# A change to a kernel

A Trainium2 kernel in Tile. Each change is traced through the code before it is run; then its result is given, and at the end why.

## The kernel

This version passes the check below. Parts that the changes do not touch are left out, as marked.

~~~python
from contextlib import ExitStack
import concourse.bass as bass
import concourse.tile as tile
from concourse import mybir
from concourse.masks import make_identity
from concourse._compat import with_exitstack
F32 = mybir.dt.float32
BF = mybir.dt.bfloat16
I32 = mybir.dt.int32
AF = mybir.ActivationFunctionType
ALU = mybir.AluOpType
AX = mybir.AxisListType
PSUM = bass.MemoryType.PSUM
DRAM = bass.MemoryType.DRAM
EPS = 1e-5
def split_edges(n_edges):
    for p in range(128, 0, -1):
        if n_edges % p == 0:
            return p, n_edges // p
@with_exitstack
def general_path(
    ctx: ExitStack,
# ... lines 23 to 34 left out
):
    nc = tc.nc
    P = 128
    N, D = x.shape
    E, A = edge_attr.shape
    L, R = weights.shape[:2]
    NT = (N + P - 1) // P
    NP = NT * P
    K = R * NP
    HI = K // P
    NLAST = N - (NT - 1) * P
    EP, ET = split_edges(E)
    S = P - 1
    T = 4 * ((E // S + 1 + 3) // 4)
    ROWS = T * S + 1
    A1 = A + 1
    W = A + 3
    PAD = float(K + 1)
    DC = D // P
    NB = (R + 1) * DC
    const = ctx.enter_context(tc.tile_pool(name="const", bufs=1))
    dram = ctx.enter_context(tc.tile_pool(name="dram", bufs=1, space=DRAM))
    table = dram.tile([ROWS, W], F32, name="table")
    attr_t = dram.tile([A1, T * P], F32, name="attr_t")
    sums = dram.tile([K, D], F32, name="sums")
    x_mid = [dram.tile([N, D], F32, name=f"x_mid{l}") for l in range(L - 1)]
    def unordered(ins, group, reason):
        tc.declare_no_dep(ins.ins, group=group, reason=reason)
        tc.add_to_no_dep_group(group, ins.ins)
    def after_all(ins, earlier):
        for e in earlier:
            tc.add_manual_dep(ins.ins, e.ins.name, mybir.DependencyInfo(
                mybir.DependencyClass.Sync, mybir.DependencyReason.DATA))
    ident = const.tile([P, P], F32, name="ident")
    make_identity(nc, ident)
    ident_b = const.tile([P, P], BF, name="ident_b")
    nc.vector.tensor_copy(ident_b, ident)
    iota_f = const.tile([P, P], F32, name="iota_f")
    nc.gpsimd.iota(iota_f, pattern=[[1, P]], base=0, channel_multiplier=0,
                   allow_small_or_imprecise_dtypes=True)
    rel = const.tile([P, P], F32, name="rel")
    nc.gpsimd.iota(rel, pattern=[[1, P]], base=0, channel_multiplier=-1,
                   allow_small_or_imprecise_dtypes=True)
    row_f = const.tile([P, 1], F32, name="row_f")
    nc.gpsimd.iota(row_f, pattern=[[1, 1]], base=0, channel_multiplier=1,
                   allow_small_or_imprecise_dtypes=True)
    before = const.tile([P, P], F32, name="before")
    nc.vector.tensor_scalar(before, rel, 0.0, None, op0=ALU.is_gt)
    after = const.tile([P, P], F32, name="after")
    nc.vector.tensor_scalar(after, rel, 0.0, None, op0=ALU.is_lt)
    shift = const.tile([P, P], F32, name="shift")
    nc.vector.tensor_scalar(shift, rel, 1.0, None, op0=ALU.is_equal)
    ones = const.tile([P, P], F32, name="ones")
    nc.vector.memset(ones, 1.0)
    b_sb = const.tile([1, L, D], F32, name="b_sb")
    nc.scalar.dma_start(b_sb, biases[None, :, :])
    ew_sb = const.tile([A1, D], F32, name="ew_sb")
    nc.scalar.dma_start(ew_sb[:A, :], edge_w)
    nc.scalar.dma_start(ew_sb[A:A1, :], edge_b[None, :])
    x0 = const.tile([P, NT, D], F32, name="x0")
# ... lines 95 to 99 left out
    inv = const.tile([P, HI], F32, name="inv")
    src_i = const.tile([P, T], I32, name="src_i")
    seg = const.tile([P, T], F32, name="seg")
    row_i = const.tile([P, T], I32, name="row_i")
    GA = 8
    with tc.tile_pool(name="keys", bufs=1) as keys, tc.tile_pool(name="hot", bufs=3) as hot, \
            tc.tile_pool(name="hist", bufs=1, space=PSUM) as hist_p:
        zero = keys.tile([P, 2048], F32, name="zero")
# ... lines 108 to 114 left out
        pad = keys.tile([P, W], F32, name="pad")
# ... lines 116 to 121 left out
        dst_i = keys.tile([EP, ET], I32, name="dst_i")
        nc.sync.dma_start(dst_i, dst.rearrange("(p t) -> p t", p=EP))
        typ_i = keys.tile([EP, ET], I32, name="typ_i")
        nc.sync.dma_start(typ_i, edge_type.rearrange("(p t) -> p t", p=EP))
        src_e = keys.tile([EP, ET], I32, name="src_e")
        nc.sync.dma_start(src_e, src.rearrange("(p t) -> p t", p=EP))
        lo_i = keys.tile([EP, ET], I32, name="lo_i")
        nc.vector.tensor_scalar(lo_i, dst_i, P - 1, None, op0=ALU.bitwise_and)
        hi_i = keys.tile([EP, ET], I32, name="hi_i")
        nc.vector.tensor_scalar(hi_i, dst_i, 7, None, op0=ALU.arith_shift_right)
        lo = keys.tile([EP, ET], BF, name="lo")
        nc.vector.tensor_copy(lo, lo_i)
        hi = keys.tile([EP, ET], BF, name="hi")
        nc.vector.scalar_tensor_tensor(hi, typ_i, float(NT), hi_i, op0=ALU.mult, op1=ALU.add)
        meta = keys.tile([EP, ET, 3], F32, name="meta")
        nc.vector.memset(meta[:, :, 0], 1.0)
        key = keys.tile([EP, ET], F32, name="key")
# ... lines 139 to 141 left out
        iota_b = keys.tile([P, HI if HI > P else P], BF, name="iota_b")
        nc.gpsimd.iota(iota_b, pattern=[[1, iota_b.shape[1]]], base=0, channel_multiplier=0,
                       allow_small_or_imprecise_dtypes=True)
        before_b = keys.tile([P, P], BF, name="before_b")
        nc.vector.tensor_copy(before_b, before)
        def one_hots(t0, g):
            oh_lo = hot.tile([EP, GA, P], BF, name="oh_lo")
            nc.vector.tensor_tensor(oh_lo[:, :g], iota_b[:EP, None, :P].to_broadcast([EP, g, P]),
                                    lo[:, t0:t0 + g, None].to_broadcast([EP, g, P]), op=ALU.is_equal)
            oh_hi = hot.tile([EP, GA, HI], BF, name="oh_hi")
            nc.vector.tensor_tensor(oh_hi[:, :g], iota_b[:EP, None, :HI].to_broadcast([EP, g, HI]),
                                    hi[:, t0:t0 + g, None].to_broadcast([EP, g, HI]), op=ALU.is_equal)
            return oh_lo, oh_hi
        count_p = hist_p.tile([P, HI], F32, name="count_p")
# ... lines 156 to 161 left out
        count = keys.tile([P, HI], F32, name="count")
        nc.vector.tensor_copy(count, count_p)
        least1 = keys.tile([P, HI], F32, name="least1")
        nc.vector.tensor_scalar(least1, count, 1.0, None, op0=ALU.max)
        nc.vector.reciprocal(inv, least1)
        run_a = keys.tile([P, HI], F32, name="run_a")
        run_b = keys.tile([P, HI], F32, name="run_b")
        nc.vector.memset(run_a[:, 0:1], 0.0)
        nc.vector.tensor_copy(run_a[:, 1:], count[:, :HI - 1])
        cur, nxt, step = run_a, run_b, 1
# ... lines 172 to 175 left out
        first_p = hist_p.tile([P, HI], F32, name="first_p")
        nc.tensor.matmul(first_p, before, count, start=True, stop=False)
        nc.tensor.matmul(first_p, ones, cur, start=False, stop=True)
        first = keys.tile([P, HI], F32, name="first")
        nc.vector.tensor_copy(first, first_p)
        used_p = hist_p.tile([P, HI], F32, name="used_p")
        nc.tensor.matmul(used_p, ident, first, start=True, stop=False, skip_group_check=True)
        place = keys.tile([EP, ET], F32, name="place")
        puts = []
        place_i = keys.tile([EP, ET], I32, name="place_i")
        with tc.tile_pool(name="rank", bufs=3) as rank, \
                tc.tile_pool(name="rank_p", bufs=2, space=PSUM) as rank_p:
            for t0 in range(0, ET, GA):
                g = min(GA, ET - t0)
                rec = rank.tile([EP, GA, W], F32, name="rec", bufs=4)
# ... lines 191 to 194 left out
                for h0 in range(0, g, 4):
                    h = min(4, g - h0)
                    row_p = rank_p.tile([P, 4, P], F32, name="row_p")
# ... lines 198 to 201 left out
                    lo_t = rank.tile([P, 4, P], F32, name="lo_t")
                    nc.vector.tensor_scalar(lo_t[:, :h, :EP], row_p[:, :h, :EP], row_f, None,
                                            op0=ALU.is_equal)
                    same = rank.tile([EP, 4, P], BF, name="same")
# ... lines 206 to 210 left out
                    for i0 in range(0, h, 2):
                        n = min(2, h - i0)
                        at_p = rank_p.tile([EP, 2, HI], F32, name="at_p")
                        for i in range(i0, i0 + n):
                            used = rank.tile([P, HI], F32, name="used", bufs=4)
# ... lines 216 to 223 left out
                        mine = rank.tile([EP, 2, HI], F32, name="mine")
# ... lines 225 to 235 left out
    with tc.tile_pool(name="prep1", bufs=1) as prep1, tc.tile_pool(name="prep", bufs=3) as prep, \
            tc.tile_pool(name="prep_p", bufs=2, space=PSUM) as prep_p:
        key1 = prep1.tile([P, T], F32, name="key1")
        for t0 in range(0, T, GA):
            g = min(GA, T - t0)
            rec = prep.tile([P, GA, W], F32, name="rec_s")
# ... lines 242 to 246 left out
            turned = prep.tile([A1, GA, P], F32, name="turned")
            for h0 in range(0, g, 4):
                h = min(4, g - h0)
                turn_p = prep_p.tile([A1, 4, P], F32, name="turn_p")
# ... lines 251 to 255 left out
        begins = prep1.tile([P, T, 2], F32, name="begins")
        for c0 in range(0, T, 512):
            c1 = min(T, c0 + 512)
            prev_p = prep_p.tile([P, 512], F32, name="prev_p")
# ... lines 260 to 262 left out
            seg_p = prep_p.tile([P, 512], F32, name="prev_p")
# ... lines 264 to 266 left out
        nowhere = prep1.tile([P, 1], F32, name="nowhere")
        nc.vector.tensor_scalar(nowhere, row_f, PAD, None, op0=ALU.add)
        minus = prep1.tile([P, 1], F32, name="minus")
        nc.vector.tensor_scalar(minus, nowhere, 1.0, -1.0, op0=ALU.add, op1=ALU.mult)
        done = prep1.tile([P, 1], F32, name="done")
        nc.vector.tensor_scalar(done, row_f, 0.0, None, op0=ALU.is_gt)
        for c0 in range(0, T, 200):
            c1 = min(T, c0 + 200)
            to_p = prep_p.tile([P, 200, 2], F32, name="to_p")
            for t0 in range(c0, c1, 4):
                h = min(4, c1 - t0)
                oh = prep.tile([P, 4, P], F32, name="oh_seg")
# ... lines 279 to 283 left out
            to = prep.tile([P, 200, 2], F32, name="to")
            nc.vector.tensor_copy(to[:, :c1 - c0], to_p[:, :c1 - c0])
            row_s = prep.tile([P, 200], F32, name="row_s")
# ... lines 287 to 290 left out
    state = ctx.enter_context(tc.tile_pool(name="state", bufs=1))
    x_sb = state.tile([P, NT, D], F32, name="x_sb")
    edge = ctx.enter_context(tc.tile_pool(name="edge", bufs=3))
    wpool = ctx.enter_context(tc.tile_pool(name="wpool", bufs=1))
    node = ctx.enter_context(tc.tile_pool(name="node", bufs=2))
    eps = const.tile([P, 1], F32, name="eps")
    nc.vector.memset(eps, EPS)
    def edge_phase(l, x_rows, readers):
        with tc.tile_pool(name=f"edge_p{l}", bufs=3, space=PSUM) as edge_p:
            last, puts = None, []
            for t0 in range(0, T, 2):
                if t0 % GA == 0:
                    g = min(GA, T - t0)
                    at = edge.tile([A1, GA, P], F32, name="at", bufs=2)
                    nc.sync.dma_start(at[:, :g, :].rearrange("a g p -> a (g p)"),
                                      attr_t[:, t0 * P:(t0 + g) * P])
                xs = edge.tile([P, 2, D], F32, name="xs", bufs=6)
                ew_p = edge_p.tile([P, 2, D], F32, name="ew_p")
# ... lines 309 to 314 left out
                oh = edge.tile([P, 2, P], F32, name="oh")
                nc.vector.tensor_tensor(oh, iota_f[:, None, :].to_broadcast([P, 2, P]),
                                        seg[:, t0:t0 + 2, None].to_broadcast([P, 2, P]), op=ALU.is_equal)
                prod = edge.tile([P, 2, D], F32, name="prod")
                nc.vector.tensor_mul(prod, ew_p, xs)
                msg = edge.tile([P, 2, D], F32, name="msg")
                nc.scalar.activation(msg, prod, AF.Relu)
                sum_p = edge_p.tile([P, 2, D], F32, name="sum_p")
# ... lines 323 to 329 left out
                res = edge.tile([P, 2, D], F32, name="res", bufs=4)
# ... lines 331 to 340 left out
    def load_weights(l):
        w_sb = wpool.tile([P, NB, D], F32, name="w_sb")
        nc.scalar.dma_start(w_sb[:, :R * DC, :], weights[l].rearrange("r (c p) e -> p (r c) e", p=P))
        nc.scalar.dma_start(w_sb[:, R * DC:, :], roots[l].rearrange("(c p) e -> p c e", p=P))
        return w_sb
    def node_phase(l, w_sb, x_in, x_out, puts):
        loads = []
        rows = sums.rearrange("(r c p) d -> c p r d", r=R, p=P)
        with tc.tile_pool(name=f"node_p{l}", bufs=2, space=PSUM) as node_p:
            for c in range(NT):
                n = P if c < NT - 1 else NLAST
                h = node.tile([P, R, D], F32, name="h", bufs=3)
                loads.append(nc.sync.dma_start(h, rows[c]))
                after_all(loads[-1], puts)
                hs = node.tile([P, R, D], F32, name="hs")
                nc.vector.tensor_mul(hs, h, inv[:, c::NT, None].to_broadcast([P, R, D]))
                t_p = node_p.tile([P, NB, P], F32, name="t_p")
# ... lines 358 to 361 left out
                t_s = node.tile([P, NB, P], F32, name="t_s")
                nc.scalar.activation(t_s[:, :NB // 2], t_p[:, :NB // 2], AF.Copy)
                nc.vector.tensor_copy(t_s[:, NB // 2:], t_p[:, NB // 2:])
                o_p = node_p.tile([P, D], F32, name="o_p")
                for k in range(NB):
                    nc.tensor.matmul(o_p, t_s[:, k, :], w_sb[:, k, :], start=(k == 0), stop=False)
                nc.tensor.matmul(o_p, ones[0:1, :], b_sb[:, l, :], start=False, stop=True)
                nc.vector.scalar_tensor_tensor(x_sb[:, c, :], o_p, 0.0, x_in[:, c, :],
                                               op0=ALU.max, op1=ALU.add)
                if x_out is not None:
                    nc.scalar.dma_start(x_out[c * P:c * P + n, :], x_sb[:n, c, :])
                    continue
                y = node.tile([P, D], F32, name="y")
                nc.vector.tensor_add(y, x_sb[:, c, :], x0[:, c, :])
                stats = node.tile([P, nc.vector.BN_STATS_DIM], F32, name="stats")
                nc.vector.bn_stats(stats, y)
                mv = node.tile([P, nc.vector.BN_AGGR_DIM], F32, name="mv")
                nc.vector.bn_aggr(mv, stats)
                std = node.tile([P, 1], F32, name="std")
                nc.scalar.activation(std, mv[:, 1:2], AF.Sqrt, bias=eps)
                rstd = node.tile([P, 1], F32, name="rstd")
                nc.vector.reciprocal(rstd, std)
                o_s = node.tile([P, D], F32, name="o_s", bufs=3)
                nc.vector.tensor_scalar(o_s, y, mv[:, 0:1], rstd, op0=ALU.subtract, op1=ALU.mult)
                nc.sync.dma_start(out[c * P:c * P + n, :], o_s[:n, :])
        return loads
    readers = zeroed
    for l in range(L):
        w_sb = load_weights(l)
        puts = edge_phase(l, x if l == 0 else x_mid[l - 1], readers)
        readers = node_phase(l, w_sb, x0 if l == 0 else x_sb, x_mid[l] if l < L - 1 else None, puts)
@with_exitstack
def ordered_path(ctx, tc, x, edge_attr, weights, roots, biases, edge_w, edge_b, out, src_i, seg, place_i, consts):
    nc = tc.nc
    P = 128
    N, D = x.shape
    E, A = edge_attr.shape
    L, R = weights.shape[:2]
    NT = (N + P - 1) // P
    T = (E + P - 1) // P
    T -= T % -2
    U = T // 2
    A1 = A + 1
    DC = D // P
    UP = P // 2
    AR = UP + A1
    WK = R * WIN
    AHEAD = 6
    order, starts, moved, least, most = schedule(N, E)
    reach = []
    for u, (lo, hi) in enumerate(zip(least, most)):
        if u < order[0]:
            reach.append((ASIDE + lo, ASIDE + hi))
        elif lo // RING == hi // RING:
            reach.append((lo % RING, hi % RING))
        else:
            reach.append((0, RING - 1))
    last_step = max(starts)
    ident, ones, iota_w = consts
    dram = ctx.enter_context(tc.tile_pool(name="dram_o", bufs=1, space=DRAM))
    ew_all = dram.tile([(U + 1) // 2, P, 4 * D], F32, name="ew_all")
    x_mid = [dram.tile([N, D], F32, name=f"x_mid{l}") for l in range(L - 1)]
    big = ctx.enter_context(tc.tile_pool(name="big", bufs=1))
    ew_sb = big.tile([P, D], F32, name="ew_sb")
# ... lines 426 to 428 left out
    x_all = big.tile([P, NT, D], F32, name="x_all")
    x_root = big.tile([P, NT, D], F32, name="x_root")
    acc = big.tile([P, DC + 1, R, ASIDE + 2 * P + WIN], F32, name="acc")
    inv = big.tile([P, NT, R], F32, name="inv")
    zero = big.tile([P, 1], F32, name="zero_o")
    nc.vector.memset(zero, 0.0)
    eps = big.tile([P, 1], F32, name="eps")
    nc.vector.memset(eps, EPS)
    full_ones = big.tile([P, P], BF, name="full_ones")
    nc.vector.memset(full_ones, 1.0)
    ans = [big.tile([P, 2, 2, UP], F32, name=f"an{i}") for i in range(3)]
# ... lines 440 to 444 left out
    nc.scalar.activation(acc[:, DC].rearrange("p r n -> p (r n)"),
                         zero.to_broadcast([P, R * (ASIDE + 2 * P + WIN)]), AF.Copy)
    nc.vector.memset(x_all[:, NT - 1, :], 0.0)
    edge = ctx.enter_context(tc.tile_pool(name="edge", bufs=2))
    wpool = ctx.enter_context(tc.tile_pool(name="wpool", bufs=1))
    ew_pool = ctx.enter_context(tc.tile_pool(name="ew_p", bufs=1, space=PSUM))
    h_pool = ctx.enter_context(tc.tile_pool(name="h_p", bufs=2, space=PSUM))
    o_pool = ctx.enter_context(tc.tile_pool(name="o_p", bufs=1, space=PSUM))
    r_pool = ctx.enter_context(tc.tile_pool(name="r_p", bufs=1, space=PSUM))
    t_pool = ctx.enter_context(tc.tile_pool(name="turn_p", bufs=1, space=PSUM))
    groups = []
    for u in order:
        if u // 2 not in groups:
            groups.append(u // 2)
    def first_of_group(p):
        return p == 0 or order[p - 1] // 2 != order[p] // 2
    def load_attrs(q):
        an = ans[groups.index(q) % 3]
        t0 = 4 * q
        full = min(4, E // P - t0)
        if full > 0:
            nc.sync.dma_start(an.rearrange("p k i a -> p (k i) a")[:, :full, :A],
                              edge_attr[t0 * P:(t0 + full) * P, :].rearrange("(g p) a -> p g a", p=P))
        if 0 <= full < 4 and (t0 + full) * P < E:
            nc.sync.dma_start(an.rearrange("p k i a -> p (k i) a")[:E - (t0 + full) * P, full, :A],
                              edge_attr[(t0 + full) * P:, :])
    def load_x(c0):
        n = min(6, NT - 1 - c0)
        if n > 0:
            nc.scalar.dma_start(x_all[:, c0:c0 + n, :], x[c0 * P:(c0 + n) * P, :].rearrange("(c p) d -> p c d", p=P))
        if c0 + 6 >= NT - 1:
            last = N - (NT - 1) * P
            nc.scalar.dma_start(x_all[:last, NT - 1, :], x[N - last:, :])
    def load_root(l):
        r_sb = wpool.tile([P, DC, D], F32, name="r_sb")
        nc.sync.dma_start(r_sb, roots[l].rearrange("(c p) e -> p c e", p=P))
        b_sb = wpool.tile([P, D], F32, name="b_sb")
        nc.sync.dma_start(b_sb, biases[l:l + 1, :].to_broadcast([P, D]))
        return r_sb, b_sb
    def load_ew(l, q):
        ew = edge.tile([P, 2, 2, D], F32, name="ew_s", bufs=4)
        if l > 0:
            n = min(2, U - 2 * q)
            nc.sync.dma_start(ew[:, :n].rearrange("p k i d -> p (k i d)"), ew_all[q, :, :n * 2 * D])
        return ew
    def layer(l, r_sb, b_sb, ews):
        x_rows = x if l == 0 else x_mid[l - 1]
        w_sb = wpool.tile([P, R * DC, D], F32, name="w_sb")
        CH = DC + 1 if l == 0 else DC
        xs, ew_ps, ats, ohs, h_ps, turns, o_ps, rs = {}, {}, {}, {}, {}, {}, {}, {}
        x0s, mvs, oh_bs, t_ss, places = {}, {}, {}, {}, []
        r_next, ews_next = (None, None), {}
        def gather(u):
            xs[u] = edge.tile([P, 2, D], F32, name="xs", bufs=8)
            for i in range(2):
                t = 2 * u + i
                nc.gpsimd.indirect_dma_start(
                    out=xs[u][:, i, :], out_offset=None, in_=x_rows[:, :],
                    in_offset=bass.IndirectOffsetOnAxis(ap=src_i[:, t:t + 1], axis=0))
        def store_ew(q):
            n = min(2, U - 2 * q)
            nc.sync.dma_start(ew_all[q, :, :n * 2 * D], ews[q][:, :n].rearrange("p k i d -> p (k i d)"))
        def pairs_of(q):
            return range(min(2, U - 2 * q))
        def turn(q):
            turns[q] = t_pool.tile([P, 2, P], F32, name="turn_p")
            for k in pairs_of(q):
                nc.tensor.transpose(turns[q][:, k, :], ans[groups.index(q) % 3][:, k].rearrange("p i a -> p (i a)"),
                                    ident)
        def keep_attrs(q):
            n = len(pairs_of(q))
            ats[q] = edge.tile([AR, 2, P], F32, name="at", bufs=1)
            nc.scalar.activation(ats[q][:, :n], turns[q][:AR, :n, :], AF.Copy)
        def make_ew(q):
            ew_ps[q] = ew_pool.tile([P, 2, 2, D], F32, name="ew_p")
            for k in pairs_of(q):
                for i in range(2):
                    nc.tensor.matmul(ew_ps[q][:, i, k, :], ats[q][i * UP:i * UP + A1, k, :],
                                     ew_sb[i * UP:i * UP + A1, :], start=True, stop=True)
        def keep_ew(q):
            ews[q] = load_ew(0, q)
            for k in pairs_of(q):
                nc.scalar.activation(ews[q][:, k], ew_ps[q][:, :, k, :], AF.Copy)
            store_ew(q)
        def weigh(u):
            nc.vector.tensor_mul(xs[u], ews[u // 2][:, u % 2], xs[u])
        def bound(u):
            nc.scalar.activation(xs[u], xs[u], AF.Relu)
        def one_hot(u):
            ohs[u] = edge.tile([P, 2, WK], F32, name="oh", bufs=3)
            nc.vector.tensor_tensor(ohs[u], iota_w[:, None, :].to_broadcast([P, 2, WK]),
                                    seg[:, 2 * u:2 * u + 2, None].to_broadcast([P, 2, WK]), op=ALU.is_equal)
            if l == 0:
                oh_bs[u] = edge.tile([P, 2, WK], BF, name="oh_b", bufs=3)
                nc.scalar.activation(oh_bs[u], ohs[u], AF.Copy)
        def reduce(u):
            h_ps[u] = h_pool.tile([P, DC + 1, WK], F32, name="h_p")
            for d in range(CH):
                for i in range(2):
                    nc.tensor.matmul(h_ps[u][:, d, :], xs[u][:, i, d * P:(d + 1) * P] if d < DC else full_ones,
                                     (ohs if d < DC else oh_bs)[u][:, i, :], start=(i == 0), stop=(i == 1))
        def add(u):
            if places[:1] != [u // 8]:
                u0 = u // 8 * 8
                k = min(4, -(-(U - u0) // 2))
                _, packed = nc.values_load_multi_w_load_instructions(
                    place_i[0:1, u0 // 2:u0 // 2 + k], engines=[mybir.EngineType.DVE], min_val=0, max_val=PACK * PACK - 1,
                    skip_runtime_bounds_check_because="each half is a place in acc")
                places[:] = [u // 8]
                for v in packed:
                    places.extend([v & (PACK - 1), v >> PACK.bit_length() - 1])
            place = nc.s_assert_within(places[1 + u % 8], *reach[u],
                                       skip_runtime_bounds_check_because="it is a place in acc")
            there = acc[:, :CH, :, bass.ds(place, WIN)]
            nc.vector.tensor_tensor(there, h_ps[u][:, :CH].rearrange("p c (r w) -> p c r w", r=R), there, op=ALU.add)
        def root_turn(c):
            rs[c] = r_pool.tile([P, 2, DC * P], F32, name="r_p")
            for d in range(DC):
                nc.tensor.transpose(rs[c][:, 0, d * P:(d + 1) * P], x_all[:, c, d * P:(d + 1) * P], ident)
        def root_turned(c):
            t_ss[c] = edge.tile([P, DC, P], F32, name="t_s", bufs=1)
            nc.scalar.activation(t_ss[c], rs[c][:, 0, :], AF.Copy)
        def root_mul(c):
            for d in range(DC):
                nc.tensor.matmul(rs[c][:, 1, :], t_ss[c][:, d, :], r_sb[:, d, :], start=(d == 0), stop=(d == DC - 1))
        def root_keep(c):
            nc.vector.tensor_add(x_root[:, c, :], rs[c][:, 1, :], b_sb)
            if l == L - 1:
                nc.vector.tensor_add(x_all[:, c, :], x_all[:, c, :], x0s[c])
        def node_mul(c, part):
            n = min(P, N - c * P)
            slot = slot_of(c)
            if part == 0:
                o_ps[c] = o_pool.tile([P, 4, D], F32, name="o_p")
            o_p = o_ps[c]
            for r in ((0, 1), (2,))[part]:
                for d in range(DC):
                    nc.tensor.matmul(o_p[:n, r, :], acc[:, d, r, slot:slot + n], w_sb[:, r * DC + d, :],
                                     start=(d == 0), stop=(d == DC - 1))
            if l == 0 and part == 1:
                for r in range(R):
                    nc.tensor.transpose(o_p[:n, 3, r:r + 1], acc[0:1, DC, r, slot:slot + n], ident[0:1, 0:1])
        def slot_of(c):
            return c % (RING // P) * P if c > 1 else ASIDE + c * P
        def move():
            there = acc[:, :CH, :, ASIDE + P:ASIDE + 2 * P]
            nc.vector.tensor_add(there, there, acc[:, :CH, :, P:2 * P])
        def wrap():
            nc.vector.tensor_add(acc[:, :CH, :, :WIN], acc[:, :CH, :, :WIN], acc[:, :CH, :, RING:ASIDE])
        def clear(slot):
            nc.scalar.activation(acc[:, :CH, :, slot:slot + P],
                                 zero[:, :, None, None].to_broadcast([P, CH, R, P]), AF.Copy)
            if slot == 0:
                nc.scalar.activation(acc[:, :CH, :, RING:ASIDE], zero[:, :, None, None].to_broadcast([P, CH, R, WIN]),
                                     AF.Copy)
        def node_end(c):
            n = min(P, N - c * P)
            o_p = o_ps[c]
            if l == 0:
                nc.vector.tensor_scalar(inv[:n, c, :], o_p[:n, 3, :R], 1.0, None, op0=ALU.max)
                nc.vector.reciprocal(inv[:n, c, :], inv[:n, c, :])
            for r in range(R):
                nc.vector.scalar_tensor_tensor(x_root[:n, c, :], o_p[:n, r, :], inv[:n, c, r:r + 1], x_root[:n, c, :],
                                               op0=ALU.mult, op1=ALU.add)
            nc.vector.scalar_tensor_tensor(x_all[:n, c, :], x_root[:n, c, :], 0.0, x_all[:n, c, :],
                                           op0=ALU.max, op1=ALU.add)
            if l < L - 1:
                nc.sync.dma_start(x_mid[l][c * P:c * P + n, :], x_all[:n, c, :])
                return
            stats = edge.tile([P, nc.vector.BN_STATS_DIM], F32, name="stats")
            nc.vector.bn_stats(stats[:n], x_all[:n, c, :])
            mv = mvs[c] = edge.tile([P, nc.vector.BN_AGGR_DIM + 1], F32, name="mv")
            nc.vector.bn_aggr(mv[:n, :nc.vector.BN_AGGR_DIM], stats[:n])
            nc.scalar.activation(mv[:n, 2:3], mv[:n, 1:2], AF.Sqrt, bias=eps[:n])
        def norm(c):
            n = min(P, N - c * P)
            mv = mvs[c]
            nc.vector.reciprocal(mv[:n, 1:2], mv[:n, 2:3])
            nc.vector.tensor_scalar(x_all[:n, c, :], x_all[:n, c, :], mv[:n, 0:1], mv[:n, 1:2],
                                    op0=ALU.subtract, op1=ALU.mult)
            nc.sync.dma_start(out[c * P:c * P + n, :], x_all[:n, c, :])
        def load_x0(c):
            n = min(P, N - c * P)
            x0s[c] = edge.tile([P, D], F32, name="x0", bufs=1)
            if n < P:
                nc.vector.memset(x0s[c], 0.0)
            nc.sync.dma_start(x0s[c][:n, :], x[c * P:c * P + n, :])
        root_at = {3 + (U - 110) * c // NT: c for c in range(NT)}
        node_at = {s: c for c, s in enumerate(starts)}
        for it in range(-9, last_step + 4):
            def pair(k):
                return order[it + k] if 0 <= it + k < U else None
            if pair(AHEAD) is not None:
                gather(pair(AHEAD))
            if l == 0 and pair(9) is not None and first_of_group(it + 9):
                load_attrs(pair(9) // 2)
            if l > 0 and pair(AHEAD) is not None and pair(AHEAD) // 2 not in ews:
                ews[pair(AHEAD) // 2] = load_ew(l, pair(AHEAD) // 2)
            if l == 0 and it >= -4 and (it + 4) % 20 == 0 and (it + 4) // 20 * 6 < NT - 1:
                load_x((it + 4) // 20 * 6)
            if it == 10:
                nc.sync.dma_start(w_sb, weights[l].rearrange("r (c p) e -> p (r c) e", p=P))
            if l == L - 1 and it + 2 in root_at:
                load_x0(root_at[it + 2])
            if l < L - 1 and it == U - 10:
                r_next = load_root(l + 1)
            if l < L - 1 and U <= it < U + 3:
                ews_next[groups[it - U]] = load_ew(l + 1, groups[it - U])
            if pair(0) is not None:
                reduce(pair(0))
            if pair(2) is not None:
                weigh(pair(2))
                bound(pair(2))
            if pair(-1) is not None:
                add(pair(-1))
            if l == 0:
                for k, work in ((3, keep_ew), (4, make_ew), (5, keep_attrs), (6, turn)):
                    if pair(k) is not None and first_of_group(it + k):
                        work(pair(k) // 2)
            if it in root_at:
                root_turn(root_at[it])
            if it - 1 in root_at:
                root_turned(root_at[it - 1])
            if it - 2 in root_at:
                root_mul(root_at[it - 2])
            if it - 3 in root_at:
                root_keep(root_at[it - 3])
            if it == moved:
                move()
            if it - 2 == moved:
                clear(P)
            if it + 1 in node_at and slot_of(node_at[it + 1]) == 0:
                wrap()
            if it in node_at:
                node_mul(node_at[it], 0)
            if it - 1 in node_at:
                node_mul(node_at[it - 1], 1)
            if it - 2 in node_at:
                clear(slot_of(node_at[it - 2]))
                node_end(node_at[it - 2])
            if it - 3 in node_at and l == L - 1:
                norm(node_at[it - 3])
            if pair(2) is not None:
                one_hot(pair(2))
        return (*r_next, ews_next)
    with tc.manual_schedule():
        state = (*load_root(0), {})
        for l in range(L):
            state = layer(l, *state)
WIN = 40
RING = 1024
ASIDE = RING + WIN
PACK = 2048
def schedule(N, E):
    P = 128
    U = -(-E // (2 * P))
    NT = -(-N // P)
    done = []
    for c in range(NT):
        edges = E * min(1.0, (P * (c + 1) / N) ** 0.5)
        done.append(U if c == NT - 1 else min(U, -(-int(edges) // (2 * P)) + 4))
    K = done[0] + done[0] % 2
    order = list(range(K, U)) + list(range(K - 1, -1, -1))
    moved = done[1] - K + 1
    starts = [0] * NT
    step = moved
    for c in range(2, NT):
        step = starts[c] = max(done[c] - K + 2, step + 3)
    whole = U - int(0.55 * K)
    starts[1] = max(whole, step + 3)
    starts[0] = max(U + 1, starts[1] + 3)
    node = lambda e: int(N * min(1.0, max(0.0, e / E)) ** 2)
    least = [node(2 * P * u - 1024) for u in range(U)]
    most = [node(2 * P * u + 1024) for u in range(U)]
    for p, u in enumerate(order):
        if u >= K:
            assert all(p < starts[c] or least[u] >= P * (c + 1) for c in range(2, NT))
            assert p < moved or least[u] >= 2 * P
            assert all(p + 1 < starts[c] or least[u] >= P * c for c in range(8, NT, 8))
            for b in range(RING // P + 1, (most[u] + WIN - 1) // P + 1):
                assert (moved if b - RING // P == 1 else starts[b - RING // P]) + 2 <= p
        else:
            assert most[u] <= 2 * P and (p < starts[1] or most[u] + WIN <= P)
    return order, starts, moved, least, most
@with_exitstack
def kernel_body(ctx, tc, x, src, dst, edge_attr, edge_type, weights, roots, biases, edge_w,
                            edge_b, out):
    nc = tc.nc
    P = 128
    N, D = x.shape
    E = src.shape[0]
    NT = (N + P - 1) // P
    J = 7
    Q = -(-E // (P * J))
    TC = Q * J
    T = (E + P - 1) // P
    T -= T % -2
    U = T // 2
    WK = 3 * WIN
    K = schedule(N, E)[0][0]
    keep = ctx.enter_context(tc.tile_pool(name="keep", bufs=1))
    ident = keep.tile([P, P], F32, name="ident_o")
    make_identity(nc, ident)
    ones = keep.tile([1, P], F32, name="ones_o")
    nc.vector.memset(ones, 1.0)
    iota_w = keep.tile([P, WK], F32, name="iota_w")
    nc.gpsimd.iota(iota_w, pattern=[[1, WK]], base=0, channel_multiplier=0,
                   allow_small_or_imprecise_dtypes=True)
    src_i = keep.tile([P, TC], I32, name="src_io")
    seg = keep.tile([P, TC], F32, name="seg_o")
    place_i = keep.tile([1, (U + 1) // 2], I32, name="place_i")
    flag = keep.tile([1, 1], I32, name="flag")
    with tc.tile_pool(name="look", bufs=1) as look, tc.tile_pool(name="look_p", bufs=2, space=PSUM) as look_p:
        def by_tile(ap, pad, name, queue):
            full, rest = divmod(E, P * J)
            raw = look.tile([Q, P * J], I32, name=name + "_raw")
            if rest:
                nc.vector.memset(raw, pad)
                queue.dma_start(raw[full:full + 1, :rest], ap[full * P * J:].rearrange("(o n) -> o n", o=1))
            queue.dma_start(raw[:full, :], ap[:full * P * J].rearrange("(q n) -> q n", q=full))
            raw_f = look.tile([Q, J, P], F32, name=name + "_rf")
            nc.vector.tensor_copy(raw_f.rearrange("q j p -> q (j p)"), raw)
            turned = look.tile([P, Q, J], F32, name=name + "_t")
            for j0 in range(0, J, 4):
                h = min(4, J - j0)
                turn = look_p.tile([P, 4, Q], F32, name="turn")
                for j in range(h):
                    nc.tensor.transpose(turn[:, j, :], raw_f[:, j0 + j, :], ident[:Q, :Q])
                nc.scalar.activation(turned.rearrange("p q j -> p j q")[:, j0:j0 + h, :], turn[:, :h, :], AF.Copy)
            return turned.rearrange("p q j -> p (q j)")
        src_t = by_tile(src, 0, "src", nc.sync)
        dst_t = by_tile(dst, 0, "dst", nc.scalar)
        typ_t = by_tile(edge_type, 1000, "typ", nc.sync)
        base = look.tile([1, U], F32, name="base")
        nc.vector.tensor_scalar(base, dst_t[0:1, 0:2 * U:2], float(N - 1), 0.0, op0=ALU.min, op1=ALU.max)
        _, _, _, least_at, most_at = schedule(N, E)
        limits = look.tile([1, 2, U], F32, name="limits")
        for k, ats in enumerate((least_at, most_at)):
            u0 = 0
            for u in range(1, U + 1):
                if u == U or ats[u] != ats[u0]:
                    nc.gpsimd.memset(limits[:, k, u0:u], float(ats[u0]))
                    u0 = u
        nc.vector.tensor_sub(limits[:, 0, :], limits[:, 0, :], base)
        nc.vector.tensor_sub(limits[:, 1, :], base, limits[:, 1, :])
        astray = look.tile([1, 1], F32, name="astray")
        nc.vector.tensor_reduce(astray, limits, AX.XY, ALU.max)
        base_p = look_p.tile([P, 512], F32, name="base_p")
        nc.tensor.matmul(base_p[:, :U], ones, base, start=True, stop=True)
        off = look.tile([P, TC], F32, name="off")
# ... lines 795 to 797 left out
        ends = look.tile([P, 4], F32, name="ends")
        nc.vector.memset(ends, 0.0)
        full, rest = divmod(E, P)
        nc.vector.tensor_reduce(ends[:, 0:1], off[:, :full], AX.X, ALU.max)
        nc.vector.tensor_reduce(ends[:, 2:3], off[:, :full], AX.X, ALU.min)
        if rest:
# ... lines 804 to 806 left out
        beyond = look.tile([P, 1], F32, name="beyond")
        nc.vector.tensor_tensor(beyond, ends[:, 0:1], ends[:, 1:2], op=ALU.max)
        nc.vector.tensor_scalar(beyond, beyond, float(1 - WIN), None, op0=ALU.add)
        nc.vector.scalar_tensor_tensor(beyond, ends[:, 2:3], -1.0, beyond, op0=ALU.mult, op1=ALU.max)
        beyond_p = look_p.tile([1, P], F32, name="beyond_p", bufs=1)
        nc.tensor.transpose(beyond_p, beyond, ident)
        worst = look.tile([1, 1], F32, name="worst")
        nc.vector.tensor_reduce(worst, beyond_p, AX.X, ALU.max)
        nc.vector.tensor_tensor(worst, worst, astray, op=ALU.max)
        nc.vector.tensor_scalar(flag, worst, 0.0, None, op0=ALU.is_gt)
        nc.vector.tensor_copy(src_i, src_t)
        base_i = look.tile([1, U + 1], I32, name="base_i")
        nc.vector.memset(base_i, 0)
        nc.vector.tensor_copy(base_i[:, :U], base)
        ring_i = look.tile([1, U + 1], I32, name="ring_i")
        nc.vector.tensor_scalar(ring_i, base_i, RING - 1, None, op0=ALU.bitwise_and)
        ring = look.tile([1, U + 1], F32, name="ring")
        nc.vector.tensor_copy(ring, ring_i)
        nc.vector.tensor_scalar(ring[:, :K], base[:, :K], float(ASIDE), None, op0=ALU.add)
        place = look.tile([1, (U + 1) // 2], F32, name="place")
        nc.vector.scalar_tensor_tensor(place, ring[:, 1::2], float(PACK), ring[:, 0:U:2], op0=ALU.mult, op1=ALU.add)
# ... lines 828 to 836 left out
_INS = ['x', 'src', 'dst', 'edge_attr_32', 'edge_type_3', 'L0_gnn_weights', 'L0_gnn_roots',
        'L0_gnn_biases', 'L0_gnn_edge_w', 'L0_gnn_edge_b']
def kernel(**inputs):
# ... lines 840 to 846 left out
    for name in _INS:
        a = _np.ascontiguousarray(inputs[name])
        arrays[f"in_{name}_dram"] = a
        args.append(nc.dram_tensor(f"in_{name}_dram", a.shape, _mybir.dt.from_np(a.dtype),
                                   kind="ExternalInput").ap())
    shape = tuple(inputs["x"].shape)
    args.append(nc.dram_tensor("out_0_dram", shape, _mybir.dt.float32, kind="ExternalOutput").ap())
# ... lines 854 to 858 left out
~~~

## The check

Each version is built for the chip and then run in the instruction-level simulator with its race detector on. The run must end, and the outputs must be finite and agree with the reference within bounds. A version can fail by a data race, a semaphore race, a deadlock, NaN or inf, wrong values, a read of memory that it has not written, or a refusal by the build. The simulator fills memory that was never written with NaN and refuses most reads of bytes that still belong to an earlier tile. Tile gives a tile its slot at its first write; tiles of one tag take their slots in the order in which the code first writes them, while other ready work may be reordered; a deadlock over slots is found when the kernel is built.

## Change 1, to the kernel above

~~~diff
--- before.py
+++ after.py
@@ -406,8 +406,8 @@
     UP = P // 2
     AR = UP + A1
     WK = R * WIN
-    AHEAD = 6
-    order, starts, moved, least, most = schedule(N, E)
+    AHEAD = 8
+    order, _, moved, least, most = schedule(N, E, 1)
     reach = []
     for u, (lo, hi) in enumerate(zip(least, most)):
         if u < order[0]:
@@ -416,7 +416,6 @@
             reach.append((lo % RING, hi % RING))
         else:
             reach.append((0, RING - 1))
-    last_step = max(starts)
     ident, ones, iota_w = consts
     dram = ctx.enter_context(tc.tile_pool(name="dram_o", bufs=1, space=DRAM))
     ew_all = dram.tile([(U + 1) // 2, P, 4 * D], F32, name="ew_all")
@@ -427,7 +426,7 @@
         nc.scalar.dma_start(ew_sb[row:row + A, :], edge_w)
         nc.scalar.dma_start(ew_sb[row + A:row + A1, :], edge_b[None, :])
     x_all = big.tile([P, NT, D], F32, name="x_all")
-    x_root = big.tile([P, NT, D], F32, name="x_root")
+    x_root = big.tile([P, ROOTS, D], F32, name="x_root")
     acc = big.tile([P, DC + 1, R, ASIDE + 2 * P + WIN], F32, name="acc")
     inv = big.tile([P, NT, R], F32, name="inv")
     zero = big.tile([P, 1], F32, name="zero_o")
@@ -447,11 +446,8 @@
     nc.vector.memset(x_all[:, NT - 1, :], 0.0)
     edge = ctx.enter_context(tc.tile_pool(name="edge", bufs=2))
     wpool = ctx.enter_context(tc.tile_pool(name="wpool", bufs=1))
-    ew_pool = ctx.enter_context(tc.tile_pool(name="ew_p", bufs=1, space=PSUM))
-    h_pool = ctx.enter_context(tc.tile_pool(name="h_p", bufs=2, space=PSUM))
     o_pool = ctx.enter_context(tc.tile_pool(name="o_p", bufs=1, space=PSUM))
     r_pool = ctx.enter_context(tc.tile_pool(name="r_p", bufs=1, space=PSUM))
-    t_pool = ctx.enter_context(tc.tile_pool(name="turn_p", bufs=1, space=PSUM))
     groups = []
     for u in order:
         if u // 2 not in groups:
@@ -482,12 +478,19 @@
         nc.sync.dma_start(b_sb, biases[l:l + 1, :].to_broadcast([P, D]))
         return r_sb, b_sb
     def load_ew(l, q):
-        ew = edge.tile([P, 2, 2, D], F32, name="ew_s", bufs=4)
+        ew = edge.tile([P, 2, 2, D], F32, name="ew_s", bufs=5)
         if l > 0:
             n = min(2, U - 2 * q)
             nc.sync.dma_start(ew[:, :n].rearrange("p k i d -> p (k i d)"), ew_all[q, :, :n * 2 * D])
         return ew
-    def layer(l, r_sb, b_sb, ews):
+    def layer(l, r_sb, b_sb, ews, pools):
+        h_pool = pools.enter_context(tc.tile_pool(name="h_p", bufs=2 if l == 0 else 5, space=PSUM))
+        if l == 0:
+            ew_pool = pools.enter_context(tc.tile_pool(name="ew_p", bufs=1, space=PSUM))
+            t_pool = pools.enter_context(tc.tile_pool(name="turn_p", bufs=1, space=PSUM))
+        LAG = 1 if l == 0 else 3
+        starts = schedule(N, E, LAG)[1]
+        moved = schedule(N, E, LAG)[2]
         x_rows = x if l == 0 else x_mid[l - 1]
         w_sb = wpool.tile([P, R * DC, D], F32, name="w_sb")
         CH = DC + 1 if l == 0 else DC
@@ -495,7 +498,7 @@
         x0s, mvs, oh_bs, t_ss, places = {}, {}, {}, {}, []
         r_next, ews_next = (None, None), {}
         def gather(u):
-            xs[u] = edge.tile([P, 2, D], F32, name="xs", bufs=8)
+            xs[u] = edge.tile([P, 2, D], F32, name="xs", bufs=16)
             for i in range(2):
                 t = 2 * u + i
                 nc.gpsimd.indirect_dma_start(
@@ -531,11 +534,11 @@
         def bound(u):
             nc.scalar.activation(xs[u], xs[u], AF.Relu)
         def one_hot(u):
-            ohs[u] = edge.tile([P, 2, WK], F32, name="oh", bufs=3)
+            ohs[u] = edge.tile([P, 2, WK], F32, name="oh", bufs=8)
             nc.vector.tensor_tensor(ohs[u], iota_w[:, None, :].to_broadcast([P, 2, WK]),
                                     seg[:, 2 * u:2 * u + 2, None].to_broadcast([P, 2, WK]), op=ALU.is_equal)
             if l == 0:
-                oh_bs[u] = edge.tile([P, 2, WK], BF, name="oh_b", bufs=3)
+                oh_bs[u] = edge.tile([P, 2, WK], BF, name="oh_b", bufs=6)
                 nc.scalar.activation(oh_bs[u], ohs[u], AF.Copy)
         def reduce(u):
             h_ps[u] = h_pool.tile([P, DC + 1, WK], F32, name="h_p")
@@ -568,7 +571,7 @@
             for d in range(DC):
                 nc.tensor.matmul(rs[c][:, 1, :], t_ss[c][:, d, :], r_sb[:, d, :], start=(d == 0), stop=(d == DC - 1))
         def root_keep(c):
-            nc.vector.tensor_add(x_root[:, c, :], rs[c][:, 1, :], b_sb)
+            nc.vector.tensor_add(x_root[:, at_root[c], :], rs[c][:, 1, :], b_sb)
             if l == L - 1:
                 nc.vector.tensor_add(x_all[:, c, :], x_all[:, c, :], x0s[c])
         def node_mul(c, part):
@@ -603,11 +606,10 @@
             if l == 0:
                 nc.vector.tensor_scalar(inv[:n, c, :], o_p[:n, 3, :R], 1.0, None, op0=ALU.max)
                 nc.vector.reciprocal(inv[:n, c, :], inv[:n, c, :])
+            root = x_root[:n, at_root[c], :]
             for r in range(R):
-                nc.vector.scalar_tensor_tensor(x_root[:n, c, :], o_p[:n, r, :], inv[:n, c, r:r + 1], x_root[:n, c, :],
-                                               op0=ALU.mult, op1=ALU.add)
-            nc.vector.scalar_tensor_tensor(x_all[:n, c, :], x_root[:n, c, :], 0.0, x_all[:n, c, :],
-                                           op0=ALU.max, op1=ALU.add)
+                nc.vector.scalar_tensor_tensor(root, o_p[:n, r, :], inv[:n, c, r:r + 1], root, op0=ALU.mult, op1=ALU.add)
+            nc.vector.scalar_tensor_tensor(x_all[:n, c, :], root, 0.0, x_all[:n, c, :], op0=ALU.max, op1=ALU.add)
             if l < L - 1:
                 nc.sync.dma_start(x_mid[l][c * P:c * P + n, :], x_all[:n, c, :])
                 return
@@ -625,13 +627,22 @@
             nc.sync.dma_start(out[c * P:c * P + n, :], x_all[:n, c, :])
         def load_x0(c):
             n = min(P, N - c * P)
-            x0s[c] = edge.tile([P, D], F32, name="x0", bufs=1)
+            x0s[c] = edge.tile([P, D], F32, name="x0", bufs=2)
             if n < P:
                 nc.vector.memset(x0s[c], 0.0)
             nc.sync.dma_start(x0s[c][:n, :], x[c * P:c * P + n, :])
-        root_at = {3 + (U - 110) * c // NT: c for c in range(NT)}
         node_at = {s: c for c, s in enumerate(starts)}
-        for it in range(-9, last_step + 4):
+        turns_of = [node_at[s] for s in sorted(node_at)]
+        at_root = {c: j % ROOTS for j, c in enumerate(turns_of)}
+        root_at = {}
+        for j, c in enumerate(turns_of):
+            step = 3 + (U - 110) * j // NT
+            if j >= ROOTS:
+                step = max(step, starts[turns_of[j - ROOTS]] + 4)
+            step = max(step, max(root_at, default=0) + 4)
+            assert step + 5 <= starts[c]
+            root_at[step] = c
+        for it in range(-9, max(starts) + 6):
             def pair(k):
                 return order[it + k] if 0 <= it + k < U else None
             if pair(AHEAD) is not None:
@@ -652,13 +663,13 @@
                 ews_next[groups[it - U]] = load_ew(l + 1, groups[it - U])
             if pair(0) is not None:
                 reduce(pair(0))
-            if pair(2) is not None:
-                weigh(pair(2))
-                bound(pair(2))
-            if pair(-1) is not None:
-                add(pair(-1))
+            if pair(3) is not None:
+                weigh(pair(3))
+                bound(pair(3))
+            if pair(-LAG) is not None:
+                add(pair(-LAG))
             if l == 0:
-                for k, work in ((3, keep_ew), (4, make_ew), (5, keep_attrs), (6, turn)):
+                for k, work in ((4, keep_ew), (5, make_ew), (6, keep_attrs), (7, turn)):
                     if pair(k) is not None and first_of_group(it + k):
                         work(pair(k) // 2)
             if it in root_at:
@@ -667,8 +678,8 @@
                 root_turned(root_at[it - 1])
             if it - 2 in root_at:
                 root_mul(root_at[it - 2])
-            if it - 3 in root_at:
-                root_keep(root_at[it - 3])
+            if it - 4 in root_at:
+                root_keep(root_at[it - 4])
             if it == moved:
                 move()
             if it - 2 == moved:
@@ -679,23 +690,25 @@
                 node_mul(node_at[it], 0)
             if it - 1 in node_at:
                 node_mul(node_at[it - 1], 1)
-            if it - 2 in node_at:
-                clear(slot_of(node_at[it - 2]))
-                node_end(node_at[it - 2])
-            if it - 3 in node_at and l == L - 1:
-                norm(node_at[it - 3])
-            if pair(2) is not None:
-                one_hot(pair(2))
+            if it - 3 in node_at:
+                node_end(node_at[it - 3])
+                clear(slot_of(node_at[it - 3]))
+            if it - 4 in node_at and l == L - 1:
+                norm(node_at[it - 4])
+            if pair(3) is not None:
+                one_hot(pair(3))
         return (*r_next, ews_next)
     with tc.manual_schedule():
         state = (*load_root(0), {})
         for l in range(L):
-            state = layer(l, *state)
+            with ExitStack() as pools:
+                state = layer(l, *state, pools)
 WIN = 40
 RING = 1024
 ASIDE = RING + WIN
+ROOTS = 16
 PACK = 2048
-def schedule(N, E):
+def schedule(N, E, lag):
     P = 128
     U = -(-E // (2 * P))
     NT = -(-N // P)
@@ -705,26 +718,26 @@
         done.append(U if c == NT - 1 else min(U, -(-int(edges) // (2 * P)) + 4))
     K = done[0] + done[0] % 2
     order = list(range(K, U)) + list(range(K - 1, -1, -1))
-    moved = done[1] - K + 1
+    moved = done[1] - K + lag
     starts = [0] * NT
     step = moved
     for c in range(2, NT):
-        step = starts[c] = max(done[c] - K + 2, step + 3)
+        step = starts[c] = max(done[c] - K + lag + 1, step + 4)
     whole = U - int(0.55 * K)
-    starts[1] = max(whole, step + 3)
-    starts[0] = max(U + 1, starts[1] + 3)
+    starts[1] = max(whole + lag, step + 4)
+    starts[0] = max(U + lag - 1, starts[1] + 4)
     node = lambda e: int(N * min(1.0, max(0.0, e / E)) ** 2)
     least = [node(2 * P * u - 1024) for u in range(U)]
     most = [node(2 * P * u + 1024) for u in range(U)]
-    for p, u in enumerate(order):
+    for p, u in enumerate(order, lag):
         if u >= K:
-            assert all(p < starts[c] or least[u] >= P * (c + 1) for c in range(2, NT))
-            assert p < moved or least[u] >= 2 * P
-            assert all(p + 1 < starts[c] or least[u] >= P * c for c in range(8, NT, 8))
+            assert all(p <= starts[c] or least[u] >= P * (c + 1) for c in range(2, NT))
+            assert p <= moved or least[u] >= 2 * P
+            assert all(p < starts[c] or least[u] >= P * c for c in range(8, NT, 8))
             for b in range(RING // P + 1, (most[u] + WIN - 1) // P + 1):
-                assert (moved if b - RING // P == 1 else starts[b - RING // P]) + 2 <= p
+                assert (moved + 2 if b - RING // P == 1 else starts[b - RING // P] + 3) < p
         else:
-            assert most[u] <= 2 * P and (p < starts[1] or most[u] + WIN <= P)
+            assert most[u] <= 2 * P and (p <= starts[1] or most[u] + WIN <= P)
     return order, starts, moved, least, most
 @with_exitstack
 def kernel_body(ctx, tc, x, src, dst, edge_attr, edge_type, weights, roots, biases, edge_w,
@@ -741,7 +754,7 @@
     T -= T % -2
     U = T // 2
     WK = 3 * WIN
-    K = schedule(N, E)[0][0]
+    K = schedule(N, E, 1)[0][0]
     keep = ctx.enter_context(tc.tile_pool(name="keep", bufs=1))
     ident = keep.tile([P, P], F32, name="ident_o")
     make_identity(nc, ident)
@@ -777,7 +790,7 @@
         typ_t = by_tile(edge_type, 1000, "typ", nc.sync)
         base = look.tile([1, U], F32, name="base")
         nc.vector.tensor_scalar(base, dst_t[0:1, 0:2 * U:2], float(N - 1), 0.0, op0=ALU.min, op1=ALU.max)
-        _, _, _, least_at, most_at = schedule(N, E)
+        _, _, _, least_at, most_at = schedule(N, E, 1)
         limits = look.tile([1, 2, U], F32, name="limits")
         for k, ats in enumerate((least_at, most_at)):
             u0 = 0
~~~

### Trace

1. The diff, in order.
   - `AHEAD` 6→8; `schedule` takes `lag`; `last_step` is dropped.
   - `x_root` shrinks from NT to `ROOTS` = 16 slots.
   - PSUM pools `h_p`, `ew_p`, `turn_p` move into `layer`. `h_p` has 2 buffers at l=0 and 5 later.
   - SBUF buffers: `ew_s` 4→5, `xs` 8→16, `oh` 3→8, `oh_b` 3→6, `x0` 1→2.
   - `root_keep` and `node_end` index `x_root` by `at_root[c]`.
   - `root_at` is built by a loop with an assert.
   - Pipeline: weigh/one_hot at pair(3), add at pair(-LAG), ew work at 4..7, root_keep at +4, node_end and clear at +3 (swapped), norm at +4.
   - `schedule`: starts spaced by 4, shifted by lag, asserts rewritten.

2. PSUM. The input sizes are not printed; D = 256 is assumed from the old pool counts. `h_p` is 3·120·4 = 1440 B, one bank. `ew_p` is 4 KiB, two banks; `o_p` 4 KiB, two; `r_p` 2 KiB, one; `turn_p` 1 KiB, one. Layer 0: 2+2+1+2+1 = 8. Layer 1: 5+2+1 = 8. This equals the 8 banks the Trainium skill gives on its PSUM page. Matmul outputs of 120 or 256 columns stay within a bank.

3. Pool lifetime. `ew_pool` and `t_pool` are used only by `turn`, `keep_attrs`, `make_ew` and `keep_ew`, all under `if l == 0`. Layer 0's last `add` is at it = U, and the loop runs to `max(starts)+5`, so every accessor is written before `with ExitStack() as pools` closes. Layer 1's h_p tiles reuse those banks, with Tile ordering writes behind old readers. The pools are the innermost, so they close in stack order.

4. h_p rotation. At l=1, `reduce(pair(0))` comes before `add(pair(-3))` in the iteration. Live tiles are positions it, it-1, it-2, it-3: four of five. At l=0: two of two.

5. Edge tiles.
   - `xs`: gather at 8, last read at 0, nine live of 16.
   - `oh`: made at 3 at the end of an iteration, read at 0; at most three of eight. `oh_b` holds three of six.
   - `ew_s` at l=1: pairs 3..8 span at most four groups of five. Three groups are preloaded at U..U+2, after the last weigh at U-3. Group 3 is loaded at it=-2, group 4 at it=0, when group 0 is finished.
   - At l=0, `keep_ew` at pair(4) precedes `weigh` at pair(3) one iteration later, so the product reads a filled tile.
   - `ans`: loaded at 9, turned at 7; at most two groups of three wait. `keep_ew`, `make_ew`, `keep_attrs`, `turn` are still called reader first, so the one-buffer `at`, `ew_p` and `turn_p` are free.

6. acc adds against node reads. With lag 3 the position-p add occurs at it = p+3; the assert enumerates from lag, so its p is that iteration. In iteration `starts[c]`, `add` precedes `node_mul`, and later adds need `least[u] >= P*(c+1)`. `move` is the same with `p <= moved`. `wrap` at starts-1 follows its add, matching `p < starts[c]`. `clear` at starts+3 follows that iteration's add, so a reused slot needs an add strictly later: `starts + 3 < p`. `moved + 2 < p` matches `clear(P)`. For c=0, `U+lag-1` is exactly the iteration of the last add, which precedes node_mul.

7. Do the asserts hold? At lag 1 they mostly restate the old ones: `p <= starts` with p shifted by one is `p_old < starts`. The ring condition becomes one iteration stricter and starts may spread by one. Lag 3 moves both sides by two. The sizes are missing, but slot b is reused eight chunks later, far more than one iteration. No failure is visible.

8. o_p, one buffer. node_mul at s and s+1, node_end at s+3, next start at s+4 or later. The last reader precedes the next writer. `clear` after `node_end` changes nothing, since node_end reads `o_p`, not `acc`.

9. x_root with 16 slots. For j ≥ 16 the step is at least `starts[turns_of[j-16]] + 4`; the old slot is last touched at starts+3 and the new write is at step+4. The write follows. The new value must exist before node_end at starts+3: `step + 5 <= starts[c]` puts root_keep before it.

10. Root order changes to chunks 2, 3, ..., then 1, 0. Is x_all loaded in time at l=0? Chunk c is loaded at -4+20·(c//6), the last chunk no later than that. Its root step is at least 4+4(c-2). c=6: 16 against 20; c=12: 36 against 44; c=18: 56 against 68. The load and the last-chunk memset come first. Chunks 0 and 1 come last, before their node_end. `load_root(l+1)` at U-10 overwrites one-buffer `r_sb`: with NT=32, U=256 as a sample, the last root step is near starts[17]+4, about 155, so its readers precede.

11. r_p, one buffer. Spacing may be exactly 4: j=0 gives step 4, and j=1 gives 8 when (U-110)/NT is below 6. At it=8 `root_turn` is called above `root_keep(root_at[4])`, which still reads the old `r_p`. Does this lock? PE's transpose waits for the DVE add. That add needs `root_mul` of it=6, already earlier on PE, and `b_sb`. DVE work before it at it=8 is weigh and `add`, needing a `reduce` that precedes root_turn on PE. There is no cycle between engine queues. A lock would need `manual_schedule` to hold one global order across engines, which is not shown. The old `x0` (one buffer, loaded at step-2, read at step+3) would have had the same shape for any spacing below 6, but that spacing is unknown, so this stays a residual risk.

12. x0 with two buffers. Loads at step-2, read at step+4; the load two roots later is at step+6 or beyond. It closes. `x_all += x0` at step+4 follows the transpose at step and precedes node_end.

13. SBUF. Growth: xs 16 KiB, ew_s 4, oh about 4.7, oh_b 1.4, x0 1, near 27 KiB, against NT-16 KiB saved. The total cannot be formed, but with NT near 32 to 40 it stays well below the limit. New operands keep their engine and memory kinds.

14. Weighing. Ordering in acc, x_root and x_all closes on printed lines. The riskiest access is `root_turn` taking the single `r_p` slot before `root_keep` in the same iteration; step 11's queue order leaves no cycle, though a strict builder could report a slot deadlock. Unprinted sizes leave small doubt on the asserts. The forecast is a pass.

Verdict before the run: it passes the check (chance of passing: 69 in 100).

### Result

The version passed the check. It also gave the right result on a Trainium2 chip.

## Why change 1 passed

A near version deadlocked:

~~~text
DeadlockException: Deadlock detected!
Tile x0_28881 (needed by I-28882, InstMemset from kernel.py::632) is waiting for a slot of tag 'x0' (without tag= or offset=, a tile's tag is its name) of pool 'edge' (bufs=1); all of that tag's slots are held by x0_28749.
Tile h_p_28933 (needed by I-28934, InstMatmult from kernel.py::547) is waiting for a slot of tag 'h_p' (without tag= or offset=, a tile's tag is its name) of pool 'h_p' (bufs=5); all of that tag's slots are held by h_p_28799, h_p_28825, h_p_28849, h_p_28884, h_p_28901.
[cut]
~~~

From that version to this one:

~~~diff
--- before.py
+++ after.py
@@ -628,5 +628,5 @@
         def load_x0(c):
             n = min(P, N - c * P)
-            x0s[c] = edge.tile([P, D], F32, name="x0", bufs=1)
+            x0s[c] = edge.tile([P, D], F32, name="x0", bufs=2)
             if n < P:
                 nc.vector.memset(x0s[c], 0.0)
~~~

The tightest place is tag `x0`. At `l == L - 1`, `load_x0` runs two iterations before a chunk's root step, and `root_keep`, which reads the tile, now runs four after it (`if it - 4 in root_at`). Root steps may be as close as 4 (`max(root_at, default=0) + 4`), so the next load can come at step+2, ahead of the read at step+4. Any spacing of 6 or less does this.

A full chunk's first write is a DMA on the sync queue. The last chunk, with `n < P`, is first written by `nc.vector.memset(x0s[c], 0.0)`. With one buffer this Vector memset waits for a tile whose reader, `tensor_add`, stands behind it on Vector.

The message shows this: `x0_28881`, needed by an InstMemset, waits while `x0_28749` holds the only slot. The five full `h_p` slots are likely a result, since the `add` calls that free them queue behind the memset.

`bufs=2` closes it: the load two roots later is at step+6 at the earliest, after step+4.

The deciding rule, that a slot goes out at first write and must have been released, comes from the account of Tile under "The check" and from the message; that the waiting memset holds back the read behind it comes from `tc.manual_schedule()`, which keeps each engine to the written order. The older kernel also had one `x0` buffer; its reads came at step+3.

The trace in hindsight. Step 12 decided it: two buffers, reads at step+4, a reload at step+6 or beyond. It did not single out the Vector memset of the last chunk, which is where the near version stopped.

Step 5 is false in "after the last weigh at U-3": weigh runs at `pair(3)`, so the last is at U-4; the conclusion stands. Step 7 says that the ring condition becomes one iteration stricter; at lag 1 that holds for the `starts` branch only, since `moved + 2 < p` with p shifted by one is the old `moved + 2 <= p`.

Step 2 assumed D = 256, and steps 7, 10 and 11 lack the sizes. The pass settles that the asserts, the space and the PSUM banks hold. It also settles step 11's doubt for the spacings that occur; whether a spacing of exactly 4 occurs on `r_p` is not shown.

To carry over. When a reader is moved later and its producers may be spaced closer, recount each tag's live tiles at the smallest spacing, and look for a first write that sits on the same in-order engine ahead of the read that frees its slot.
